# A change to a kernel

A Trainium2 kernel in Tile for eight cores. Each change is traced through the code before it is run; then its result is given, and at the end why.

## The inputs

From the reference program:

~~~python
kernel_name = 'mk_sandwich_d1_jaxref_r4_d6cbc8'
~~~

The reference program's inputs, by name, type and shape, before any split over the cores:

~~~text
L0_attn_x: bfloat16 [4, 1024, 256]
L0_attn_W_in: bfloat16 [512, 256]
L0_attn_conv_w: bfloat16 [256, 3]
L0_attn_W_x: bfloat16 [96, 256]
L0_attn_W_dt: bfloat16 [256, 64]
L0_attn_b_dt: bfloat16 [256]
L0_attn_A_log: bfloat16 [256, 16]
L0_attn_D_param: bfloat16 [256]
L0_attn_W_C: bfloat16 [256, 16]
L0_attn_W_out: bfloat16 [256, 256]
L0_ffn_gate_w: bfloat16 [8, 256]
L0_ffn_W1: bfloat16 [8, 256, 1024]
L0_ffn_b1: bfloat16 [8, 1024]
L0_ffn_W2: bfloat16 [8, 1024, 256]
L0_ffn_b2: bfloat16 [8, 256]
L0_ffn_sW1: bfloat16 [256, 1024]
L0_ffn_sb1: bfloat16 [1024]
L0_ffn_sW2: bfloat16 [1024, 256]
L0_ffn_sb2: bfloat16 [256]
~~~

## The kernel

This version passes the check below.

~~~python
from concourse import mybir
import concourse.bass as bass
from concourse.replica_groups import get_hbm_peer, logical_to_physical_core_id
from concourse.kernels.custom_comms.operand import get_peer_info
from concourse.libnrt import PhysicalAddress
F32 = mybir.dt.float32
BF = mybir.dt.bfloat16
ALU = mybir.AluOpType
AF = mybir.ActivationFunctionType
POOL = mybir.EngineType.Pool
ENG = mybir.EngineType
T, D, N, R, H, F, E = 1024, 256, 16, 64, 256, 1024, 8
L = 512
NCH = T // L
HL = L // 2
TB = HL // 128
C = 96
EPS = 1e-5
DTEPS = 1e-5
def input_shard_spec():
    return {
        "L0_attn_x": (("core_a", "core_b"), None, None),
        "L0_attn_W_dt": ("hbm", None),
        "L0_attn_b_dt": ("hbm",),
        "L0_attn_A_log": ("hbm", None),
        "L0_attn_D_param": ("hbm",),
        "L0_attn_W_C": ("hbm", None),
    }
def rank_pa(arm, r):
    base = arm.logical - arm.logical % 8
    phys = logical_to_physical_core_id(base + r, arm.node_id_4)
    return PhysicalAddress.from_phys(phys % 128, node_id=arm.node_id_4)
def kernel(tc, ins, outs):
    nc = tc.nc
    from contextlib import ExitStack
    with ExitStack() as ctx:
        _body(ctx, tc, nc, ins, outs)
def _body(ctx, tc, nc, ins, outs):
    I = lambda n: ins["L0_attn_" + n]
    G = lambda n: ins["L0_ffn_" + n]
    V, S, P_, PE = nc.vector, nc.scalar, nc.gpsimd, nc.tensor
    cst = ctx.enter_context(tc.sbuf_pool(name="cst", bufs=1))
    drm = ctx.enter_context(tc.tile_pool(name="drm", bufs=1, space=bass.MemoryType.DRAM))
    wk = ctx.enter_context(tc.sbuf_pool(name="wk", bufs=2))
    ps = ctx.enter_context(tc.psum_pool(name="ps", bufs=1))
    def psum(tag, shape, dt=F32):
        return ps.tile(shape, dt, name=tag, tag=tag, bufs={"w": 4, "bx": 2, "ss": 1, "acc": 1}[tag])
    spid = nc.sync.partition_id()
    sh = spid % 2
    x = I("x")[0]
    xt = wk.tile([128, 8, D], BF, name="xt", tag="p4", bufs=4)
    xv = x.rearrange("(j p) d -> p j d", p=128)
    nc.sync.dma_start(out=xt[:, 0:3], in_=xv[:, 0:3])
    nc.scalar.dma_start(out=xt[:, 3:5], in_=xv[:, 3:5])
    win = cst.tile([128, 4, D], BF, name="win")
    Win = I("W_in")
    cw = cst.tile([128, 2, 3], BF, name="cw")
    wxd = cst.tile([64, D], BF, name="wxd")
    wxb = cst.tile([16, D], BF, name="wxb")
    wxc = cst.tile([16, D], BF, name="wxc")
    wdt = cst.tile([128, R], BF, name="wdt")
    wc = cst.tile([128, N], BF, name="wc")
    vec = cst.tile([128, 2], BF, name="vec")
    alog = cst.tile([128, N], BF, name="alog")
    gw = cst.tile([8, H], BF, name="gw")
    nc.sync.dma_start(out=cw[:], in_=I("conv_w").rearrange("(k p) j -> p k j", p=128))
    nc.scalar.dma_start(out=win[:], in_=Win.rearrange("(k p) d -> p k d", p=128))
    wout = cst.tile([128, 2, D], BF, name="wout")
    nc.scalar.dma_start(out=wout[:], in_=I("W_out").rearrange("(k p) d -> p k d", p=128))
    nc.scalar.dma_start(out=alog[:], in_=I("A_log")[:, :])
    nc.sync.dma_start(out=wdt[:], in_=I("W_dt")[:, :])
    nc.sync.dma_start(out=wc[:], in_=I("W_C")[:, :])
    nc.sync.dma_start(out=wxd[:], in_=I("W_x")[0:64, :])
    nc.scalar.dma_start(out=wxb[:], in_=I("W_x")[64:80, :])
    nc.sync.dma_start(out=wxc[:], in_=I("W_x")[80:96, :])
    nc.sync.dma_start(out=gw[:], in_=G("gate_w")[:, :])
    with nc.allow_non_contiguous_dma(reason="per-partition vectors"):
        nc.sync.dma_start(out=vec[:, 0:1], in_=I("b_dt")[:].rearrange("(p o) -> p o", o=1))
        nc.sync.dma_start(out=vec[:, 1:2], in_=I("D_param")[:].rearrange("(p o) -> p o", o=1))
    nc.sync.dma_start(out=xt[:, 5:8], in_=xv[:, 5:8])
    xres = cst.tile([128, NCH, TB, D], BF, name="xres")
    for c in range(NCH):
        nc.sync.dma_start(
            out=xres[:, c],
            in_=x[bass.ds(sh * HL + c * L, HL), :].rearrange("(j p) d -> p j d", p=128))
    yr = cst.tile([128, NCH, HL], BF, name="yr")
    b1 = cst.tile([8, E, 128], BF, name="b1")
    nc.sync.dma_start(out=b1[:], in_=G("b1").rearrange("e (k f) -> k e f", k=8))
    sb1 = cst.tile([8, 128], BF, name="sb1")
    nc.sync.dma_start(out=sb1[:], in_=G("sb1").rearrange("(k f) -> k f", k=8))
    b2 = cst.tile([8, H], BF, name="b2")
    nc.sync.dma_start(out=b2[0:8], in_=G("b2")[:, :])
    sb2 = cst.tile([1, H], BF, name="sb2")
    nc.sync.dma_start(out=sb2[:], in_=G("sb2").rearrange("(o f) -> o f", o=1))
    sw1 = cst.tile([128, 2, F], BF, name="sw1")
    nc.sync.dma_start(out=sw1[:], in_=G("sW1").rearrange("(k p) f -> p k f", p=128))
    sw2 = cst.tile([128, 8, H], BF, name="sw2")
    nc.sync.dma_start(out=sw2[:], in_=G("sW2").rearrange("(k p) f -> p k f", p=128))
    big = drm.tile([NCH, 128, 8, TB, D], BF, name="big")
    w1 = cst.tile([128, E, 2, F], BF, name="w1")
    w2 = cst.tile([128, E, 8, H], BF, name="w2")
    def load_experts(es, after=None):
        for e in es:
            for dst, src in ((w1[:, e], G("W1")[e].rearrange("(k p) f -> p k f", p=128)),
                             (w2[:, e], G("W2")[e].rearrange("(k p) f -> p k f", p=128))):
                d = nc.sync.dma_start(out=dst, in_=src)
                if after is not None:
                    tc.add_manual_dep(d.ins, after.ins.name,
                                      mybir.DependencyInfo(mybir.DependencyClass.Sync, mybir.DependencyReason.DATA),
                                      reason="keeps the queues free for the exchange")
    load_experts(range(4))
    ident = cst.tile([128, 128], BF, name="ident")
    xnT = wk.tile([128, 2, T + 2], BF, name="xnT", tag="xnT", bufs=1)
    mhalf = cst.tile([128, 8], F32, name="mhalf")
    tri = cst.tile([128, 128], BF, name="tri")
    ones = cst.tile([128, 128], BF, name="ones")
    io = cst.tile([128, C], F32, name="io")
    iob = cst.tile([128, C], BF, name="iob")
    sl = cst.tile([128, N], BF, name="sl")
    mv = cst.tile([128, 8, 2], F32, name="mv")
    rs = cst.tile([128, 8], F32, name="rs")
    cwf = cst.tile([128, 2, 3], F32, name="cwf")
    dg = cst.tile([128, 2, 3, 128], BF, name="dg")
    wcv = wk.tile([128, 2, 2, 3, 128], BF, name="wcv", tag="Pm", bufs=1)
    wdtT = cst.tile([64, 128], BF, name="wdtT")
    wcT = cst.tile([16, 128], BF, name="wcT")
    wbg = cst.tile([128, 48], BF, name="wbg")
    wbT = wbg[:, 0:32].rearrange("p (k n) -> p k n", k=2)
    gT = wbg[:, 32:48].rearrange("p (k n) -> p k n", k=2)
    wdc = cst.tile([128, 2, 2, 128], BF, name="wdc")
    vecf = cst.tile([128, 2], F32, name="vecf")
    xs = cst.tile([128, 2, T], BF, name="xs")
    sp = cst.tile([128, T], F32, name="sp")
    sz = cst.tile([128, NCH, TB, D], BF, name="sz")
    wzT = cst.tile([128, 2, D], BF, name="wzT")
    woT = cst.tile([128, 2, D], BF, name="woT")
    gsn = cst.tile([128, 8], F32, name="gsn")
    bT = cst.tile([128, 72], F32, name="bT")
    sb1T = bT[:, 64:72]
    def ln_stats(in_ap, mv_ap):
        st = wk.tile([128, 6], F32, name="st", tag="st", bufs=8)
        V.bn_stats(out=st[:], in_=in_ap)
        V.bn_aggr(out=mv_ap, in_=st[:])
    def rstd(out_ap, var_ap, eps=EPS):
        w = out_ap.shape[1]
        ve = wk.tile([128, 8], F32, name="ve", tag="ve", bufs=4)
        P_.tensor_scalar(out=ve[:, 0:w], in0=var_ap, scalar1=eps, scalar2=None, op0=ALU.add)
        P_.tensor_tensor(out=out_ap, in0=ve[:, 0:w], in1=mhalf[:, 0:w], op=ALU.pow)
    def attn_xn(lo_, hi_):
        for j in range(lo_, hi_):
            V.tensor_scalar(out=xt[:, j], in0=xt[:, j], scalar1=mv[:, j, 0:1], scalar2=rs[:, j:j + 1],
                            op0=ALU.subtract, op1=ALU.mult)
    def attn_tr(lo_, hi_, copy=None):
        j = lo_
        while j < hi_:
            w = min(2, hi_ - j)
            pt = psum("w", [128, 2, 256])
            for hb in range(2):
                for i in range(w):
                    PE.matmul(pt[:, hb, i * 128:(i + 1) * 128], xt[:, j + i, hb * 128:(hb + 1) * 128], ident[:],
                              start=True, stop=True)
            (copy or S.copy)(xnT[:, :, 1 + j * 128:1 + (j + w) * 128], pt[:, :, 0:w * 128])
            j += w
    na = cst.tile([128, N], F32, name="na")
    nab = cst.tile([128, N], F32, name="nab")
    def xs_mm(pt, c, k, lo_=0, hi_=6):
        for i in range(lo_, hi_):
            hb, j = i // 3, i % 3
            PE.matmul(pt[:], wcv[:, hb, k, j], xnT[:, hb, c * L + j:c * L + j + L], start=i == 0, stop=i == 5)
    def tanh_(pt):
        e_ = wk.tile([128, 512], F32, name="sil", tag="f2k", bufs=4)
        S.activation(e_[:], pt[:], AF.Tanh)
        return e_
    def silu_mult(out, pt, e_):
        V.scalar_tensor_tensor(out=out, in0=e_, scalar=1.0, in1=pt, op0=ALU.add, op1=ALU.mult)
    def dt_mm(c):
        pt = psum("w", [128, 512])
        for k in range(2):
            PE.matmul(pt[:], wdc[:, k, 0], xs[:, k, c * L:(c + 1) * L], start=k == 0, stop=k == 1)
        return pt
    def tr_weight(src, dst, sc):
        pt = psum("bx", [128, 512])
        for hb in range(2):
            for k in range(2):
                PE.matmul(pt[:, hb * 256 + k * 128:hb * 256 + (k + 1) * 128], src(k, hb), ident[:], start=True, stop=True)
        return lambda: S.activation(dst[:], pt[:].rearrange("p (h e) -> p h e", h=2), AF.Copy, scale=sc)
    def z_mm(c):
        pt = psum("w", [128, 512])
        for tb in range(TB):
            for hb in range(2):
                PE.matmul(pt[:, tb * 256:(tb + 1) * 256],
                          xnT[:, hb, bass.ds(ph * HL + (1 + c * L + tb * 128), 128)],
                          wzT[:, hb], start=hb == 0, stop=hb == 1)
        return pt
    out_v = outs[0].rearrange("b (c h j p) d -> p b h c j d", c=NCH, h=2, p=128)
    out_w = outs[0].rearrange("b (c q p) d -> p b c q d", c=NCH, p=128)
    Ans = {}
    Us = {}
    def exps(c, lo_=0, hi_=N):
        for n in range(lo_, hi_):
            An = Ans[c, n] = wk.tile([128, L], F32, name="An", tag="An", bufs=16)
            S.activation(An[:], sp[:, c * L:(c + 1) * L], AF.Exp, bias=nab[:, n:n + 1], scale=na[:, n:n + 1])
    def prep_b(c):
        pt = psum("w", [128, 512])
        for q in range(L // 128):
            for k in range(2):
                PE.matmul(pt[:, q * 16:(q + 1) * 16], xs[:, k, c * L + q * 128:c * L + (q + 1) * 128], wbT[:, k],
                          start=k == 0, stop=k == 1)
        return pt
    def prep_b2(c, pt):
        bt = wk.tile([128, L // 128, N], BF, name="bt", tag="bt", bufs=2)
        V.tensor_copy(bt[:], pt[:, 0:(L // 128) * 16].rearrange("p (q n) -> p q n", n=N))
        Us[c, "bt"] = bt
    def prep_u(c):
        u = wk.tile([128, L], BF, name="u", tag="u", bufs=1)
        V.scalar_tensor_tensor(out=u[:], in0=sp[:, c * L:(c + 1) * L], scalar=DTEPS, in1=xs[:, bass.ds(vh, 1), c * L:(c + 1) * L].rearrange("p o t -> p (o t)"),
                               op0=ALU.add, op1=ALU.mult)
        pt = psum("w", [128, 512])
        for q in range(L // 128):
            PE.matmul(pt[:, q * 128:(q + 1) * 128], u[:, q * 128:(q + 1) * 128], ident[:], start=True, stop=True)
        uT = wk.tile([128, L // 128, 128], BF, name="uT", tag="uT", bufs=2)
        Us[c, "uT"] = uT
        (V.tensor_copy if c == 0 else S.copy)(uT[:], pt[:].rearrange("p (q d) -> p q d", d=128))
    def prep_c(c):
        pt = psum("w", [128, 512])
        for k in range(2):
            PE.matmul(pt[:], wdc[:, k, 1], xs[:, k, c * L:(c + 1) * L], start=k == 0, stop=k == 1)
        cb = wk.tile([128, L], BF, name="cb", tag="cb", bufs=2)
        S.copy(cb[:], pt[:])
        Us[c, "cb"] = cb
    def diag(c, n):
        if (c, "dg", n) in Us:
            return
        dgb = Us[c, "dg", n] = wk.tile([128, L // 128, 128], BF, name="dgb", tag="dgb", bufs=4)
        P_.affine_select(out=dgb[:], in_=Us[c, "bt"][:, :, n:n + 1].to_broadcast([128, L // 128, 128]),
                         compare_op=ALU.is_equal, fill=0.0, base=0,
                         pattern=[[0, L // 128], [-1, 128]], channel_multiplier=1)
    def heat(pt, k):
        for _ in range(k):
            PE.matmul(pt[:], ident[:], xnT[:, 0, 0:512], start=True, stop=True)
    def bx_mm(c, n, hot=None):
        diag(c, n)
        bx = Us[c, "bx", n] = psum("bx", [128, L])
        heat(bx, 1 if hot is None else hot)
        for q in range(L // 128):
            PE.matmul(bx[:, q * 128:(q + 1) * 128], Us[c, "uT"][:, q], Us[c, "dg", n][:, q], start=True, stop=True)
    def scan_pe(c, n, ss, hot=None):
        def acc():
            PE.matmul(ss[:], ident[:], Us.pop((c, "sn", n))[:], start=n == 0, stop=n == N - 1)
        if n == N - 1:
            acc()
        if n + 2 < N:
            bx_mm(c, n + 2, hot)
        elif c + 1 < NCH:
            bx_mm(c + 1, n + 2 - N, hot)
        if n < N - 1:
            acc()
    def scan_dve(c, n):
        sn = Us[c, "sn", n] = wk.tile([128, L], BF, name="sn", tag="sn", bufs=3)
        Us["last"] = V.tensor_tensor_scan(out=sn[:], data0=Ans[c, n][:], data1=Us[c, "bx", n][:],
                             initial=0.0 if c == 0 else sl[:, n:n + 1], op0=ALU.mult, op1=ALU.add)
        if n + 3 < N:
            diag(c, n + 3)
        elif c + 1 < NCH:
            diag(c + 1, n + 3 - N)
        if c + 1 < NCH:
            P_.tensor_copy(sl[:, n:n + 1], sn[:, L - 1:L])
    def scan_y(c, ss):
        cs = slice(c * L, (c + 1) * L)
        cb = Us[c, "cb"]
        t1 = wk.tile([128, L], F32, name="t1", tag="f2k", bufs=4)
        V.tensor_tensor(out=t1[:], in0=ss[:], in1=cb[:], op=ALU.mult)
        y = wk.tile([128, L], BF, name="y", tag="y", bufs=2)
        V.scalar_tensor_tensor(out=y[:], in0=xs[:, bass.ds(vh, 1), cs].rearrange("p o t -> p (o t)"), scalar=vecf[:, 1:2], in1=t1[:], op0=ALU.mult, op1=ALU.add)
        return y
    def route(c, y, st):
        x1 = wk.tile([128, TB, H], F32, name="x1", tag="x1", bufs=2)
        hi = wk.tile([128, TB, H], BF, name="hi", tag="hi", bufs=2)
        xh = wk.tile([128, TB, H], BF, name="xh", tag="xh", bufs=1)
        lo = wk.tile([128, TB, H], BF, name="lo", tag="lo", bufs=1)
        gt = wk.tile([128, TB, H], F32, name="gt", tag="f2k", bufs=4)
        mv1 = wk.tile([128, 2, TB, 2], F32, name="mv1", tag="mv1", bufs=2)
        rs1 = wk.tile([128, 2, TB], F32, name="rs1", tag="rs1", bufs=2)
        pt = psum("w", [128, 512])
        if c == 0:
            heat(pt, 4)
        for tb in range(TB):
            PE.matmul(pt[:, tb * 256:(tb + 1) * 256], y[:, bass.ds(ph * HL + tb * 128, 128)], woT[:, bass.ds(ph, 1)].rearrange("p o d -> p (o d)"), start=True, stop=False)
            PE.matmul(pt[:, tb * 256:(tb + 1) * 256], yr[:, c, tb * 128:(tb + 1) * 128], woT[:, bass.ds(1 - ph, 1)].rearrange("p o d -> p (o d)"), start=False, stop=True)
        yield "proj"
        V.tensor_tensor(out=gt[:], in0=pt[:].rearrange("p (j d) -> p j d", j=TB), in1=sz[:, c], op=ALU.mult)
        for tb in range(TB):
            ln_stats(gt[:, tb], mv1[:, 0, tb])
        rstd(rs1[:, 0], mv1[:, 0, :, 1])
        yield "ln1"
        for tb in range(TB):
            V.tensor_scalar(out=gt[:, tb], in0=gt[:, tb], scalar1=mv1[:, 0, tb, 0:1], scalar2=rs1[:, 0, tb:tb + 1],
                            op0=ALU.subtract, op1=ALU.mult)
        V.tensor_tensor(out=xh[:], in0=gt[:], in1=xres[:, c], op=ALU.add)
        V.tensor_tensor(out=x1[:], in0=gt[:], in1=xres[:, c], op=ALU.add)
        xT = wk.tile([128, 2, 2, HL], BF, name="xT", tag="xT", bufs=1)
        def transp(src, dst, hot=0):
            pt = psum("w", [128, 512])
            if c == 0:
                heat(pt, hot)
            for hb in range(2):
                for tb in range(TB):
                    o = hb * HL + tb * 128
                    PE.matmul(pt[:, o:o + 128], src[:, tb, hb * 128:(hb + 1) * 128], ident[:], start=True, stop=True)
            S.copy(dst, pt[:].rearrange("p (k t) -> p k t", k=2))
        transp(xh, xT[:, 0], 6)
        V.tensor_tensor(out=lo[:], in0=x1[:], in1=xh[:], op=ALU.subtract)
        yield "xh"
        transp(lo, xT[:, 1], 1)
        for tb in range(TB):
            ln_stats(x1[:, tb], mv1[:, 1, tb])
        rstd(rs1[:, 1], mv1[:, 1, :, 1])
        yield "lo"
        pl = psum("w", [128, 512])
        for tb in range(TB):
            i = 0
            for src in range(2):
                for hb in range(2):
                    PE.matmul(pl[:, tb * 8:(tb + 1) * 8], xT[:, src, hb, tb * 128:(tb + 1) * 128], gT[:, hb],
                              start=i == 0, stop=i == 3)
                    i += 1
        for tb in range(TB):
            V.tensor_scalar(out=hi[:, tb], in0=x1[:, tb], scalar1=mv1[:, 1, tb, 0:1], scalar2=rs1[:, 1, tb:tb + 1],
                            op0=ALU.subtract, op1=ALU.mult)
        hT = wk.tile([128, 2, HL], BF, name="hT", tag="hT", bufs=2)
        transp(hi, hT[:], 0)
        st["hT"] = hT
        lg = wk.tile([128, TB, E], F32, name="lg", tag="lg", bufs=2)
        for tb in range(TB):
            V.scalar_tensor_tensor(out=lg[:, tb], in0=gsn[:], scalar=mv1[:, 1, tb, 0:1], in1=pl[:, tb * 8:(tb + 1) * 8],
                                   op0=ALU.mult, op1=ALU.add)
        m8 = wk.tile([128, TB, 8], F32, name="m8", tag="m8", bufs=2)
        i8 = wk.tile([128, TB, 8], mybir.dt.uint16, name="i8", tag="i8", bufs=2)
        for tb in range(TB):
            V.max(out=m8[:, tb], in_=lg[:, tb])
            V.max_index(out=i8[:, tb], in_max=m8[:, tb], in_values=lg[:, tb])
        mk = wk.tile([128, 2, TB, E], F32, name="mk", tag="mk", bufs=2)
        mb = wk.tile([128, TB, E], BF, name="mb", tag="mb", bufs=2)
        V.tensor_tensor(out=mk[:], in0=io[:, 0:8].unsqueeze(1).unsqueeze(1).to_broadcast([128, 2, TB, E]),
                        in1=i8[:, :, 0:2].rearrange("p j k -> p k j").unsqueeze(3).to_broadcast([128, 2, TB, E]), op=ALU.is_equal)
        V.tensor_tensor(out=mb[:], in0=mk[:, 0], in1=mk[:, 1], op=ALU.add)
        yield "mb"
        pp = psum("w", [128, 512])
        if c == 0:
            heat(pp, 1)
        for tb in range(TB):
            PE.matmul(pp[:, tb * 8:(tb + 1) * 8], tri[:], mb[:, tb], start=True, stop=tb == 0)
            for q in range(tb):
                PE.matmul(pp[:, tb * 8:(tb + 1) * 8], ones[:], mb[:, q], start=False, stop=q == tb - 1)
        for tb in range(TB):
            PE.matmul(pp[:, TB * 8:TB * 8 + 8], ones[:], mb[:, tb], start=tb == 0, stop=tb == TB - 1)
        yield "pp"
        big_ = wk.tile([128, TB, E], F32, name="big_", tag="big_", bufs=2)
        V.tensor_scalar(out=big_[:], in0=mb[:], scalar1=-1024.0, scalar2=1024.0, op0=ALU.mult, op1=ALU.add)
        pos = wk.tile([128, TB, E], F32, name="pos", tag="pos", bufs=2)
        V.tensor_tensor(out=pos[:], in0=pp[:, 0:TB * 8].rearrange("p (j e) -> p j e", e=E), in1=big_[:], op=ALU.add)
        Pm = wk.tile([128, TB, E, C], BF, name="Pm", tag="Pm", bufs=1)
        posb = wk.tile([128, TB, E], BF, name="posb", tag="posb", bufs=2)
        V.tensor_copy(posb[:], pos[:])
        for hf in range(2):
            V.tensor_tensor(
                out=Pm[:, :, 4 * hf:4 * hf + 4], in0=iob[:].unsqueeze(1).unsqueeze(1).to_broadcast([128, TB, 4, C]),
                in1=posb[:, :, 4 * hf:4 * hf + 4].unsqueeze(3).to_broadcast([128, TB, 4, C]), op=ALU.is_equal)
        yield "pm"
        xg = wk.tile([128, 2, E, C], BF, name="xg", tag="xg", bufs=2)
        for hf in range(2):
            for hb in range(2):
                pt = psum("w", [128, 512])
                if c == 0 and hf == 0 and hb == 0:
                    heat(pt, 4)
                for tb in range(TB):
                    PE.matmul(pt[:, 0:4 * C], hi[:, tb, hb * 128:(hb + 1) * 128], Pm[:, tb, 4 * hf:4 * hf + 4],
                              start=tb == 0, stop=tb == TB - 1)
                (V.tensor_copy if hb and c else S.copy)(xg[:, hb, 4 * hf:4 * hf + 4], pt[:, 0:4 * C].rearrange("p (e c) -> p e c", e=4))
        df = wk.tile([128, TB], F32, name="df", tag="df", bufs=2)
        V.tensor_tensor(out=df[:], in0=m8[:, :, 0], in1=m8[:, :, 1], op=ALU.subtract)
        V.tensor_tensor(out=df[:], in0=df[:], in1=rs1[:, 1], op=ALU.mult)
        wa = wk.tile([128, TB, 2], F32, name="wa", tag="wa", bufs=2)
        th = wk.tile([128, TB], F32, name="th", tag="th", bufs=2)
        S.activation(th[:], df[:], AF.Tanh, scale=0.5)
        V.tensor_scalar(out=wa[:, :, 0], in0=th[:], scalar1=0.5, scalar2=0.5, op0=ALU.mult, op1=ALU.add)
        V.tensor_scalar(out=wa[:, :, 1], in0=th[:], scalar1=-0.5, scalar2=0.5, op0=ALU.mult, op1=ALU.add)
        wt = wk.tile([128, TB, E], F32, name="wt", tag="wt", bufs=2)
        wtb = wk.tile([128, TB, E], BF, name="wtb", tag="wtb", bufs=2)
        for tb in range(TB):
            V.tensor_scalar(out=mk[:, 0, tb], in0=mk[:, 0, tb], scalar1=wa[:, tb, 0:1], scalar2=None, op0=ALU.mult)
            V.scalar_tensor_tensor(out=wtb[:, tb], in0=mk[:, 1, tb], scalar=wa[:, tb, 1:2], in1=mk[:, 0, tb],
                                   op0=ALU.mult, op1=ALU.add)
        cmx = wk.tile([1, 1], mybir.dt.int32, name="cmx", tag="cmx", bufs=2)
        V.tensor_reduce(out=cmx[:], in_=pp[0:1, TB * 8:TB * 8 + 8], op=ALU.max, axis=mybir.AxisListType.X)
        st.update(x1=x1, xg=xg, Pm=Pm, wtb=wtb, hi=hi, posb=posb, cmx=cmx)
    def shared_units(c, st):
        u = []
        st["sg"] = sg = {}
        def w1u(f2):
            if f2 == 0:
                sg["t"] = wk.tile([128, 8, HL], BF, name="sg", tag="p4", bufs=4)
            pt = psum("w", [128, 512])
            for f in range(2):
                fb = 2 * f2 + f
                for hb in range(2):
                    PE.matmul(pt[:, f * HL:(f + 1) * HL], sw1[:, hb, fb * 128:(fb + 1) * 128], st["hT"][:, hb],
                              start=hb == 0, stop=hb == 1)
            for f in range(2):
                fb = 2 * f2 + f
                S.activation(sg["t"][:, fb], pt[:, f * HL:(f + 1) * HL], AF.Gelu, bias=sb1T[:, fb:fb + 1])
        def w2u(tb, fh):
            if tb == 0 and fh == 0:
                st["accp"] = psum("acc", [128, TB, H])
                PE.matmul(st["accp"][:], ones[0:1, :], sb2[:].unsqueeze(1).to_broadcast([1, TB, H]), start=True, stop=False)
            for fb in range(4 * fh, 4 * fh + 4):
                PE.matmul(st["accp"][:, tb], sg["t"][:, fb, tb * 128:(tb + 1) * 128], sw2[:, fb], start=False, stop=False)
        return ([(0.55, lambda f2=f2: w1u(f2)) for f2 in range(4)], [(0.55, lambda tb=tb, fh=fh: w2u(tb, fh)) for tb in range(TB) for fh in range(2)])
    def expert_units(c, st):
        hgs, yss = {}, {}
        def slotw():
            pw = psum("w", [128, 512])
            for e in range(E):
                for tb in range(TB):
                    PE.matmul(pw[0:C, e * 8:e * 8 + 8], st["Pm"][:, tb, e], st["wtb"][:, tb, 0:8], start=tb == 0, stop=tb == TB - 1)
            ws = st["ws"] = wk.tile([C, E * 8], F32, name="ws", tag="ws", bufs=2)
            S.copy(ws[:], pw[0:C, 0:E * 8])
        def b2u():
            pw = psum("w", [128, 512])
            for tb in range(TB):
                PE.matmul(pw[0:8, tb * 128:(tb + 1) * 128], st["wtb"][:, tb], ident[:], start=True, stop=True)
            wtT = wk.tile([8, HL], BF, name="wtT", tag="wtT", bufs=2)
            S.copy(wtT[:], pw[0:8, 0:HL])
            st["wtT"] = wtT
        def b2m():
            for tb in range(TB):
                PE.matmul(st["accp"][:, tb], st["wtT"][:, tb * 128:(tb + 1) * 128], b2[:], start=False, stop=False)
        def smu(e2):
            if e2 == 0:
                st["Sm"] = wk.tile([C, E, HL], BF, name="Sm", tag="p4", bufs=4)
            pt = psum("w", [128, 512])
            for e in range(2):
                for tb in range(TB):
                    o = e * HL + tb * 128
                    PE.matmul(pt[0:C, o:o + 128], st["Pm"][:, tb, 2 * e2 + e], ident[:], start=True, stop=True)
            (S.copy if c == 0 else V.tensor_copy)(st["Sm"][:, 2 * e2:2 * e2 + 2], pt[0:C, :].rearrange("p (e t) -> p e t", e=2))
        def A(e, f4):
            if f4 == 0:
                hgs[e] = wk.tile([128, 8, C], BF, name="hg", tag="hg", bufs=2)
            hg = hgs[e]
            pt = psum("w", [128, 512])
            pb = c == 0 and f4 == 1 and e in (2, 4, 6, 7)
            if pb:
                PE.matmul(pt[:, 0:4 * C], b1[:, e], ident[0:8, 4 * f4:4 * f4 + 4].unsqueeze(2).to_broadcast([8, 4, C]),
                          start=True, stop=False)
            for f in range(4):
                fb = 4 * f4 + f
                for hb in range(2):
                    PE.matmul(pt[:, f * C:(f + 1) * C], w1[:, e, hb, fb * 128:(fb + 1) * 128], st["xg"][:, hb, e],
                              start=hb == 0 and not pb, stop=hb == 1 and (f == 3 or not pb))
            if pb:
                S.activation(hg[:, 4 * f4:4 * f4 + 4], pt[:, 0:4 * C].rearrange("p (f c) -> p f c", f=4), AF.Gelu)
                return
            if c == 0:
                for f in range(4):
                    q = e * 8 + 4 * f4 + f
                    S.activation(hg[:, 4 * f4 + f], pt[:, f * C:(f + 1) * C], AF.Gelu, bias=bT[:, q:q + 1])
                return
            hp = wk.tile([128, 4, C], F32, name="hp", tag="f2k", bufs=4)
            V.tensor_tensor(out=hp[:], in0=pt[:, 0:4 * C].rearrange("p (f c) -> p f c", f=4), op=ALU.add,
                            in1=bT[:, e * 8 + 4 * f4:e * 8 + 4 * f4 + 4].unsqueeze(2).to_broadcast([128, 4, C]))
            S.activation(hg[:, 4 * f4:4 * f4 + 4], hp[:], AF.Gelu)
        pys = {}
        def B0(e):
            py = pys[e] = psum("w", [128, 512])
            for fb in range(4):
                PE.matmul(py[0:C, 0:H], hgs[e][:, fb], w2[:, e, fb], start=fb == 0, stop=False)
        def B(e):
            py = pys[e]
            for fb in range(4, 8):
                PE.matmul(py[0:C, 0:H], hgs[e][:, fb], w2[:, e, fb], start=False, stop=fb == 7)
            ys = yss[e] = wk.tile([C, H], BF, name="ys", tag="ys", bufs=2)
            S.activation(ys[:], py[0:C, 0:H], AF.Copy, scale=st["ws"][:, e * 9:e * 9 + 1])
        def Dm(e):
            for tb in range(TB):
                PE.matmul(st["accp"][:, tb], st["Sm"][:, e, tb * 128:(tb + 1) * 128], yss[e][:], start=False,
                          stop=e == E - 1 and tb == TB - 1)
        u = {}
        for e in range(E):
            u["A%d0" % e] = (0.45, lambda e=e: A(e, 0))
            u["A%d1" % e] = (0.45, lambda e=e: A(e, 1))
            u["b%d" % e] = (0.55, lambda e=e: B0(e))
            u["B%d" % e] = (0.55, lambda e=e: B(e))
            u["D%d" % e] = (0.3, lambda e=e: Dm(e))
        for e2 in range(4):
            u["S%d" % e2] = (0.3, lambda e2=e2: smu(e2))
        u["W"] = (0.5, slotw)
        u["T"] = (0.2, b2u)
        u["b"] = (0.2, b2m)
        u["O"] = (0.5, lambda: overflow(c, st))
        return u
    class Fill:
        def __init__(self):
            self.q = []
        def __call__(self, us):
            while self.q and us > 0.2:
                cost, fn = self.q.pop(0)
                fn()
                us -= cost
    def overflow(c, st):
        cnt = nc.values_load(st["cmx"][0:1, 0:1], min_val=0, max_val=HL)
        with tc.If(cnt > C, preferred_fallthrough_block=False):
            with tc.For_i(0, E) as e:
                for r in range(1, -(-HL // C)):
                    posr = wk.tile([128, TB], BF, name="posr", tag="posr", bufs=1)
                    V.tensor_scalar(out=posr[:].unsqueeze(2), in0=st["posb"][:, :, bass.ds(e, 1)], scalar1=float(-r * C), scalar2=None,
                                    op0=ALU.add)
                    Pr = wk.tile([128, TB, C], BF, name="Pr", tag="lo", bufs=1)
                    V.tensor_tensor(out=Pr[:], in0=iob[:].unsqueeze(1).to_broadcast([128, TB, C]),
                                    in1=posr[:].unsqueeze(2).to_broadcast([128, TB, C]), op=ALU.is_equal)
                    pt = psum("w", [128, 512])
                    for hb in range(2):
                        for tb in range(TB):
                            PE.matmul(pt[:, hb * C:(hb + 1) * C], st["hi"][:, tb, hb * 128:(hb + 1) * 128], Pr[:, tb],
                                      start=tb == 0, stop=tb == TB - 1)
                    xr = wk.tile([128, 2, C], BF, name="xr", tag="xr", bufs=1)
                    V.tensor_copy(xr[:], pt[:, 0:2 * C].rearrange("p (k c) -> p k c", k=2))
                    pt = psum("w", [128, 512])
                    for tb in range(TB):
                        PE.matmul(pt[0:C, tb * 128:(tb + 1) * 128], Pr[:, tb], ident[:], start=True, stop=True)
                    for tb in range(TB):
                        PE.matmul(pt[0:C, HL:HL + 8], Pr[:, tb], st["wtb"][:, tb], start=tb == 0, stop=tb == TB - 1)
                    Sr = wk.tile([C, HL], BF, name="Sr", tag="xh", bufs=1)
                    wr = wk.tile([C, 8], F32, name="wr", tag="wr", bufs=1)
                    V.tensor_copy(Sr[:], pt[0:C, 0:HL])
                    V.tensor_copy(wr[:], pt[0:C, HL:HL + 8])
                    wr1 = wk.tile([C, 1], F32, name="wr1", tag="wr1", bufs=1)
                    V.tensor_copy(wr1[:], wr[:, bass.ds(e, 1)])
                    hg = wk.tile([128, 8, C], BF, name="hgo", tag="hgo", bufs=1)
                    for f4 in range(2):
                        pt = psum("w", [128, 512])
                        for f in range(4):
                            fb = 4 * f4 + f
                            for hb in range(2):
                                PE.matmul(pt[:, f * C:(f + 1) * C],
                                          w1[:, bass.ds(e, 1), hb, fb * 128:(fb + 1) * 128].rearrange("p o f -> p (o f)"),
                                          xr[:, hb], start=hb == 0, stop=hb == 1)
                        hp = wk.tile([128, 4, C], F32, name="hp", tag="f2k", bufs=4)
                        V.tensor_tensor(out=hp[:], in0=pt[:, 0:4 * C].rearrange("p (f c) -> p f c", f=4), op=ALU.add,
                                        in1=bT[:, bass.ds(e * 8 + 4 * f4, 4)].unsqueeze(2).to_broadcast([128, 4, C]))
                        S.activation(hg[:, 4 * f4:4 * f4 + 4], hp[:], AF.Gelu)
                    py = psum("w", [128, 512])
                    for fb in range(8):
                        PE.matmul(py[0:C, 0:H], hg[:, fb], w2[:, bass.ds(e, 1), fb].rearrange("p o f -> p (o f)"),
                                  start=fb == 0, stop=fb == 7)
                    ys = wk.tile([C, H], BF, name="yso", tag="u", bufs=1)
                    S.activation(ys[:], py[0:C, 0:H], AF.Copy, scale=wr1[:])
                    for tb in range(TB):
                        PE.matmul(st["accp"][:, tb], Sr[:, tb * 128:(tb + 1) * 128], ys[:], start=False, stop=False)
    def final(c, st):
        x1, acc = st["x1"], [st["accp"][:, tb] for tb in range(TB)]
        mv2 = wk.tile([128, TB, 2], F32, name="mv2", tag="mv2", bufs=2)
        rs2 = wk.tile([128, TB], F32, name="rs2", tag="rs2", bufs=2)
        ob = wk.tile([128, TB, H], BF, name="ob", tag="ob", bufs=2)
        of = wk.tile([128, TB, H], F32, name="of", tag="f2k", bufs=4)
        st["ob"] = ob
        for tb in range(TB):
            ln_stats(acc[tb], mv2[:, tb])
        rstd(rs2[:], mv2[:, :, 1])
        yield
        for tb in range(TB):
            V.tensor_scalar(out=of[:, tb], in0=acc[tb], scalar1=mv2[:, tb, 0:1], scalar2=rs2[:, tb:tb + 1],
                            op0=ALU.subtract, op1=ALU.mult)
            V.tensor_tensor(out=ob[:, tb], in0=of[:, tb], in1=x1[:, tb], op=ALU.add)
    def exchange(cc, send_y, send_o):
        for arm in tc.SwitchCoreId([POOL], n=128):
            r = arm.logical % 8
            h = r & 1
            if send_y is not None:
                c, y = send_y
                p = get_hbm_peer(arm.pa)
                cc.remote_dma(yr[:, c], y[:, (1 - h) * HL:(2 - h) * HL], remote_sem=cc.sems[c], pid=p.peer_pid,
                              routing_id=p.peer_routing_id, dma_engine_mask=p.peer_dma_mask)
            if send_o is not None:
                c, ob = send_o
                sem = cc.sems[NCH + c]
                if r != 0:
                    p = get_peer_info(arm.pa, rank_pa(arm, 0))
                    cc.remote_dma(big[c, :, r], ob[:], remote_sem=sem, pid=p.peer_pid,
                                  routing_id=p.peer_routing_id, dma_engine_mask=p.peer_dma_mask)
                else:
                    tot = sum(bin(get_peer_info(rank_pa(arm, q), arm.pa).peer_dma_mask).count("1") for q in range(1, 8))
                    cc.wait_inc(sem, tot, acquire=[big[c, :, 1:]])
        if send_y is not None:
            cc.wait_inc(cc.sems[send_y[0]], 16, acquire=[yr[:, send_y[0]]])
    def final_last(c, st):
        x1, acc = st["x1"], [st["accp"][:, tb] for tb in range(TB)]
        mv2 = wk.tile([128, TB, 2], F32, name="mv2", tag="mv2", bufs=2)
        rs2 = wk.tile([128, TB], F32, name="rs2", tag="rs2", bufs=2)
        nb = wk.tile([128, 1], F32, name="nb", tag="nb", bufs=1)
        ob = st["ob"] = wk.tile([128, TB, H], BF, name="ob", tag="ob", bufs=2)
        of = wk.tile([128, TB, H], F32, name="of", tag="f2k", bufs=4)
        ln_stats(acc[0], mv2[:, 0])
        rstd(rs2[:, 0:1], mv2[:, 0:1, 1])
        ln_stats(acc[1], mv2[:, 1])
        rstd(rs2[:, 1:2], mv2[:, 1:2, 1])
        V.tensor_scalar(out=of[:, 0], in0=acc[0], scalar1=mv2[:, 0, 0:1], scalar2=rs2[:, 0:1], op0=ALU.subtract, op1=ALU.mult)
        V.tensor_tensor(out=ob[:, 0], in0=of[:, 0], in1=x1[:, 0], op=ALU.add)
        V.scalar_tensor_tensor(out=nb[:], in0=mv2[:, 1, 0:1], scalar=-1.0, in1=rs2[:, 1:2], op0=ALU.mult, op1=ALU.mult)
        S.activation(of[:, 1], acc[1], AF.Identity, bias=nb[:], scale=rs2[:, 1:2])
        yield
        V.tensor_tensor(out=ob[:, 1], in0=of[:, 1], in1=x1[:, 1], op=ALU.add)
    def send_block(cc, c, ob, tb):
        for arm in tc.SwitchCoreId([POOL], n=128):
            r = arm.logical % 8
            sem = cc.sems[NCH + c + tb]
            if r != 0:
                p = get_peer_info(arm.pa, rank_pa(arm, 0))
                cc.remote_dma(big[c, :, r, tb], ob[:, tb], remote_sem=sem, pid=p.peer_pid,
                              routing_id=p.peer_routing_id, dma_engine_mask=p.peer_dma_mask)
            else:
                tot = sum(bin(get_peer_info(rank_pa(arm, q), arm.pa).peer_dma_mask).count("1") for q in range(1, 8))
                cc.wait_inc(sem, tot, acquire=[big[c, :, 1:, tb]])
    def store_block(c, ob, tb):
        o = outs[0].rearrange("b (c h j p) d -> c j p b h d", c=NCH, h=2, p=128)[c, tb]
        v = big[c, :, :, tb].rearrange("p (b h) d -> p b h d", h=2)
        with tc.If(spid == 0):
            nc.sync.dma_start(out=o[:, 0, 0], in_=ob[:, tb])
            nc.sync.dma_start(out=o[:, :, 1], in_=v[:, :, 1])
            nc.sync.dma_start(out=o[:, 1:4, 0], in_=v[:, 1:4, 0])
    def store(c, ob):
        o = outs[0].rearrange("b (c q p) d -> c p b q d", c=NCH, p=128)[c]
        with tc.If(spid == 0):
            nc.sync.dma_start(out=o[:, 0, 0:TB], in_=ob[:])
            nc.sync.dma_start(out=o[:, 0, TB:], in_=big[c, :, 1])
            for b in range(1, 4):
                nc.sync.dma_start(out=o[:, b], in_=big[c, :, 2 * b:2 * b + 2].rearrange("p h j d -> p (h j) d"))
    with tc.manual_schedule(engines={ENG.PE, ENG.Activation, ENG.DVE, ENG.Pool}):
        warm = wk.tile([128, 512], BF, name="warm", tag="y", bufs=2)
        V.memset(warm[:], 0.5)
        vh = nc.vector.partition_id() % 2
        ph = nc.tensor.partition_id() % 2
        wps = psum("acc", [128, 512])
        def warmup(k):
            for i in range(k):
                PE.matmul(wps[:], warm[:, 0:128], warm[:], start=True, stop=True)
        warmup(12)
        P_.memset(ident[:], 1.0)
        P_.affine_select(out=ident[:], in_=ident[:], compare_op=ALU.is_equal, fill=0.0, base=0,
                         pattern=[[-1, 128]], channel_multiplier=1)
        P_.memset(xnT[:, :, 0:1], 0.0)
        P_.memset(xnT[:, :, T + 1:T + 2], 0.0)
        P_.memset(mhalf[:], -0.5)
        P_.memset(ones[:], 1.0)
        P_.memset(tri[:], 1.0)
        P_.affine_select(out=tri[:], in_=tri[:], compare_op=ALU.is_gt, fill=0.0, base=0,
                         pattern=[[1, 128]], channel_multiplier=-1)
        P_.iota(io[:], [[1, C]], base=0, channel_multiplier=0, allow_small_or_imprecise_dtypes=True)
        P_.tensor_copy(iob[:], io[:])
        S.preload_act_table_set("exp_and_others")
        S.activation(na[:], alog[:], AF.Exp)
        S.preload_act_table_set("silu_and_others")
        for j in range(3):
            ln_stats(xt[:, j], mv[:, j])
        rstd(rs[:, 0:3], mv[:, 0:3, 1])
        for j in range(3, 5):
            ln_stats(xt[:, j], mv[:, j])
        rstd(rs[:, 3:5], mv[:, 3:5, 1])
        V.tensor_copy(cwf[:], cw[:])
        def wconv(k):
            for j in range(3):
                V.tensor_scalar(out=dg[:, k, j], in0=ident[:], scalar1=cwf[:, k, j:j + 1], scalar2=0.5, op0=ALU.mult, op1=ALU.mult)
        def wconv_mm(k):
            for hb in range(2):
                pt = psum("w", [128, 512])
                PE.matmul(pt[:, 0:384], win[:, k, hb * 128:(hb + 1) * 128], dg[:, k], start=True, stop=True)
                S.copy(wcv[:, hb, k], pt[:, 0:384].rearrange("p (j e) -> p j e", j=3))
        wconv(0)
        attn_xn(0, 5)
        wconv(1)
        for j in range(5, 8):
            ln_stats(xt[:, j], mv[:, j])
        rstd(rs[:, 5:8], mv[:, 5:8, 1])
        ev_z = tr_weight(lambda k, hb: win[:, 2 + k, hb * 128:(hb + 1) * 128], wzT, 0.5)
        ev_o = tr_weight(lambda k, hb: wout[:, k, hb * 128:(hb + 1) * 128], woT, 1.0)
        wconv_mm(0)
        warmup(1)
        attn_tr(0, 5)
        wconv_mm(1)
        warmup(2)
        ptw = psum("w", [128, 512])
        PE.matmul(ptw[0:64, 0:128], wdt[:], ident[:], start=True, stop=True)
        PE.matmul(ptw[0:16, 128:256], wc[:], ident[:], start=True, stop=True)
        PE.matmul(ptw[:, 256:272], wxb[:, 0:128], ident[0:16, 0:16], start=True, stop=True)
        PE.matmul(ptw[:, 272:288], wxb[:, 128:256], ident[0:16, 0:16], start=True, stop=True)
        PE.matmul(ptw[:, 288:296], gw[:, 0:128], ident[0:8, 0:8], start=True, stop=True)
        PE.matmul(ptw[:, 296:304], gw[:, 128:256], ident[0:8, 0:8], start=True, stop=True)
        S.copy(wdtT[:], ptw[0:64, 0:128])
        S.copy(wcT[:], ptw[0:16, 128:256])
        S.copy(wbg[:], ptw[:, 256:304])
        pts = [psum("w", [128, 512]) for _ in range(2)]
        xs_mm(pts[0], 0, 0)
        ev_z()
        S.activation(xs[:, 0, 0:L], pts[0][:], AF.Silu, scale=2.0)
        ev_o()
        ptw = psum("w", [128, 512])
        for k in range(2):
            PE.matmul(ptw[:, k * 256:k * 256 + 128], wxd[:, k * 128:(k + 1) * 128], wdtT[:], start=True, stop=True)
            PE.matmul(ptw[:, k * 256 + 128:k * 256 + 256], wxc[:, k * 128:(k + 1) * 128], wcT[:], start=True, stop=True)
        xs_mm(pts[1], 0, 1)
        V.tensor_copy(wdc[:], ptw[:].rearrange("p (k j d) -> p k j d", k=2, j=2))
        V.tensor_copy(vecf[:], vec[:])
        V.tensor_scalar(out=na[:], in0=na[:], scalar1=-1.0, scalar2=None, op0=ALU.mult)
        V.tensor_scalar(out=nab[:], in0=na[:], scalar1=DTEPS, scalar2=None, op0=ALU.mult)
        attn_xn(5, 8)
        attn_tr(5, 8, V.tensor_copy)
        S.activation(xs[:, 1, 0:L], pts[1][:], AF.Silu, scale=2.0)
        S.preload_act_table_set("softplus")
        pt = dt_mm(0)
        S.activation(sp[:, 0:L], pt[:], AF.Softplus, bias=vecf[:, 0:1])
        S.preload_act_table_set("exp_and_others")
        prep_b2(0, prep_b(0))
        for n in range(3):
            diag(0, n)
        prep_u(0)
        exps(0, 0, 5)
        bx_mm(0, 0)
        bx_mm(0, 1)
        xs1 = [psum("w", [128, 512]) for _ in range(2)]
        ss = psum("ss", [128, L])
        for n in range(N):
            scan_dve(0, n)
            scan_pe(0, n, ss, 0 if n < 7 else 1)
            if n < 6:
                xs_mm(xs1[n // 3], 1, n // 3, 2 * (n % 3), 2 * (n % 3) + 2)
            if n == 1:
                exps(0, 5, 7)
            if n == 2:
                e0 = tanh_(xs1[0])
                exps(0, 7, 9)
                pt = psum("w", [128, 512])
                PE.matmul(pt[:, 64:72], sb1[:], ident[0:8, 0:8], start=True, stop=True)
                for e in range(E):
                    PE.matmul(pt[:, e * 8:(e + 1) * 8], b1[:, e], ident[0:8, 0:8], start=True, stop=True)
                for hb in range(2):
                    PE.matmul(pt[:, 72:80], ones[:], gT[:, hb], start=hb == 0, stop=hb == 1)
                S.copy(bT[:], pt[:, 0:72])
                S.activation(gsn[:], pt[:, 72:80], AF.Copy, scale=-1.0)
            if n == 5:
                silu_mult(xs[:, 0, L:2 * L], xs1[0][:], e0[:])
                e1 = tanh_(xs1[1])
                exps(0, 9, 10)
                ptz0 = z_mm(0)
                ez0 = tanh_(ptz0)
                exps(0, 10, 16)
            if n == 7:
                silu_mult(xs[:, 1, L:2 * L], xs1[1][:], e1[:])
                ptd = dt_mm(1)
                S.preload_act_table_set("softplus")
                S.activation(sp[:, L:2 * L], ptd[:], AF.Softplus, bias=vecf[:, 0:1])
                S.preload_act_table_set("exp_and_others")
                ptb = prep_b(1)
            if n == 8:
                silu_mult(sz[:, 0], ptz0[:].rearrange("p (j d) -> p j d", j=TB), ez0[:].rearrange("p (j d) -> p j d", j=TB))
            if n == 9:
                prep_b2(1, ptb)
                prep_c(0)
            if n == 11:
                cc = ctx.enter_context(
                    tc.collective(replica_groups=[list(range(8))], shared_outs=[yr[:], big[:]], sems=2 * NCH + 1))
            if n == 13:
                prep_u(1)
                exps(1, 0, 6)
        y0 = scan_y(0, ss)
        diag(1, 3)
        exchange(cc, (0, y0), None)
        f0, f1 = {}, {}
        ss1 = psum("ss", [128, L])
        fill = Fill()
        pend = []
        nx = [0]
        def flush(hot=None):
            while pend:
                scan_pe(1, pend.pop(0), ss1, hot)
        def scans(k):
            for _ in range(k):
                if nx[0] < N:
                    scan_dve(1, nx[0])
                    pend.append(nx[0])
                    nx[0] += 1
        scans(1)
        load_experts(range(4, E), after=Us["last"])
        scans(1)
        exps(1, 6, 16)
        nsc = {"proj": 0, "ln1": 1, "xh": 0, "lo": 1, "mb": 0, "pp": 0, "pm": 2}
        u0, u1 = expert_units(0, f0), expert_units(1, f1)
        sa0, sb0 = shared_units(0, f0)
        sa1, sb1_ = shared_units(1, f1)
        def pick(u, o):
            return [u[k] for k in o.split()]
        for lab in route(0, y0, f0):
            flush()
            scans(nsc[lab])
            if lab == "lo":
                ptz1 = z_mm(1)
                ez1 = tanh_(ptz1)
            if lab == "xh":
                S.preload_act_table_set("gelu_and_others")
            if lab == "pp":
                for _, fn in sa0[0:3]:
                    fn()
            if lab == "pm":
                silu_mult(sz[:, 1], ptz1[:].rearrange("p (j d) -> p j d", j=TB), ez1[:].rearrange("p (j d) -> p j d", j=TB))
        rest = "S0 b0 B0 A20 A21 S1 S2 S3 b1 B1 D0"
        for e in range(3, E):
            rest += " A%d0 A%d1 b%d B%d D%d" % (e, e, e - 1, e - 1, e - 2)
        fill.q = pick(u0, "A00 A01") + sa0[3:] + pick(u0, "A10 A11 W T") + sb0 + pick(u0, "b " + rest + " b7 B7") + sa1[0:1] + pick(u0, "D6") + sa1[1:2] + pick(u0, "D7")
        fill(0.9)
        flush(0)
        while nx[0] < N:
            scans(1)
            fill(0.5)
            flush(0)
            if nx[0] == 10:
                prep_c(1)
        y1 = scan_y(1, ss1)
        exchange(cc, (1, y1), None)
        fill(2.0)
        overflow(0, f0)
        fl = {"proj": 0, "ln1": 4.3, "xh": 1.0, "lo": 2.4, "mb": 1.1, "pp": 0, "pm": 1.8}
        for lab in route(1, y1, f1):
            fill(fl[lab])
        fill(100)
        fin = final(0, f0)
        next(fin)
        for _, fn in pick(u1, "A00 A01"):
            fn()
        next(fin, None)
        fill.q = sa1[2:4] + pick(u1, "W T A10 A11") + sb1_ + pick(u1, "b O " + rest + " b7 B7 D6 D7")
        exchange(cc, None, (0, f0["ob"]))
        fill(100)
        fin = final_last(1, f1)
        next(fin)
        send_block(cc, 1, f1["ob"], 0)
        for _ in fin:
            pass
    store(0, f0["ob"])
    store_block(1, f1["ob"], 0)
    send_block(cc, 1, f1["ob"], 1)
    store_block(1, f1["ob"], 1)
~~~

## The check

Each version is built for the chip and then run in the instruction-level simulator with its race detector on. The run must end, and the outputs must be finite and agree with the reference within bounds. A version can fail by a data race, a semaphore race, a deadlock, NaN or inf, wrong values, a read of memory that it has not written, or a refusal by the build. The simulator fills memory that was never written with NaN and refuses most reads of bytes that still belong to an earlier tile. Tile gives a tile its slot at its first write; tiles of one tag take their slots in the order in which the code first writes them, while other ready work may be reordered; a deadlock over slots is found when the kernel is built.

## Change 1, to the kernel above

~~~diff
--- before.py
+++ after.py
@@ -449,7 +449,7 @@
                 hgs[e] = wk.tile([128, 8, C], BF, name="hg", tag="hg", bufs=2)
             hg = hgs[e]
             pt = psum("w", [128, 512])
-            pb = c == 0 and f4 == 1 and e in (2, 4, 6, 7)
+            pb = f4 == 1 and (e < 2 if c else e >= 2)
             if pb:
                 PE.matmul(pt[:, 0:4 * C], b1[:, e], ident[0:8, 4 * f4:4 * f4 + 4].unsqueeze(2).to_broadcast([8, 4, C]),
                           start=True, stop=False)
@@ -461,7 +461,7 @@
             if pb:
                 S.activation(hg[:, 4 * f4:4 * f4 + 4], pt[:, 0:4 * C].rearrange("p (f c) -> p f c", f=4), AF.Gelu)
                 return
-            if c == 0:
+            if c == 0 or e < 2:
                 for f in range(4):
                     q = e * 8 + 4 * f4 + f
                     S.activation(hg[:, 4 * f4 + f], pt[:, f * C:(f + 1) * C], AF.Gelu, bias=bT[:, q:q + 1])
@@ -539,16 +539,15 @@
                     hg = wk.tile([128, 8, C], BF, name="hgo", tag="hgo", bufs=1)
                     for f4 in range(2):
                         pt = psum("w", [128, 512])
+                        PE.matmul(pt[:, 0:4 * C], b1[:, bass.ds(e, 1)].rearrange("p o f -> p (o f)"),
+                                  ident[0:8, 4 * f4:4 * f4 + 4].unsqueeze(2).to_broadcast([8, 4, C]), start=True, stop=False)
                         for f in range(4):
                             fb = 4 * f4 + f
                             for hb in range(2):
                                 PE.matmul(pt[:, f * C:(f + 1) * C],
                                           w1[:, bass.ds(e, 1), hb, fb * 128:(fb + 1) * 128].rearrange("p o f -> p (o f)"),
-                                          xr[:, hb], start=hb == 0, stop=hb == 1)
-                        hp = wk.tile([128, 4, C], F32, name="hp", tag="f2k", bufs=4)
-                        V.tensor_tensor(out=hp[:], in0=pt[:, 0:4 * C].rearrange("p (f c) -> p f c", f=4), op=ALU.add,
-                                        in1=bT[:, bass.ds(e * 8 + 4 * f4, 4)].unsqueeze(2).to_broadcast([128, 4, C]))
-                        S.activation(hg[:, 4 * f4:4 * f4 + 4], hp[:], AF.Gelu)
+                                          xr[:, hb], start=False, stop=hb == 1 and f == 3)
+                        S.activation(hg[:, 4 * f4:4 * f4 + 4], pt[:, 0:4 * C].rearrange("p (f c) -> p f c", f=4), AF.Gelu)
                     py = psum("w", [128, 512])
                     for fb in range(8):
                         PE.matmul(py[0:C, 0:H], hg[:, fb], w2[:, bass.ds(e, 1), fb].rearrange("p o f -> p (o f)"),
@@ -807,26 +806,28 @@
             if lab == "xh":
                 S.preload_act_table_set("gelu_and_others")
             if lab == "pp":
-                for _, fn in sa0[0:3]:
+                prep_c(1)
+                for _, fn in sa0[0:2]:
                     fn()
             if lab == "pm":
                 silu_mult(sz[:, 1], ptz1[:].rearrange("p (j d) -> p j d", j=TB), ez1[:].rearrange("p (j d) -> p j d", j=TB))
         rest = "S0 b0 B0 A20 A21 S1 S2 S3 b1 B1 D0"
         for e in range(3, E):
             rest += " A%d0 A%d1 b%d B%d D%d" % (e, e, e - 1, e - 1, e - 2)
-        fill.q = pick(u0, "A00 A01") + sa0[3:] + pick(u0, "A10 A11 W T") + sb0 + pick(u0, "b " + rest + " b7 B7") + sa1[0:1] + pick(u0, "D6") + sa1[1:2] + pick(u0, "D7")
+        q0 = sa0[2:4] + pick(u0, "A00 A01 A10 A11 W T S0 S1 b0 B0 A20 A21 S2 S3 b1 B1") + sb0[0:1] + pick(u0, "A30")
+        q0 += sb0[1:2] + pick(u0, "A31") + sb0[2:4] + pick(u0, "b O D0 b2 B2 D1")
+        for e in range(4, E):
+            q0 += pick(u0, "A%d0 A%d1 b%d B%d D%d" % (e, e, e - 1, e - 1, e - 2))
+        fill.q = q0 + pick(u0, "b7 B7") + sa1[0:1] + pick(u0, "D6") + sa1[1:2] + pick(u0, "D7")
         fill(0.9)
         flush(0)
         while nx[0] < N:
             scans(1)
             fill(0.5)
             flush(0)
-            if nx[0] == 10:
-                prep_c(1)
         y1 = scan_y(1, ss1)
         exchange(cc, (1, y1), None)
         fill(2.0)
-        overflow(0, f0)
         fl = {"proj": 0, "ln1": 4.3, "xh": 1.0, "lo": 2.4, "mb": 1.1, "pp": 0, "pm": 1.8}
         for lab in route(1, y1, f1):
             fill(fl[lab])
@@ -836,7 +837,7 @@
         for _, fn in pick(u1, "A00 A01"):
             fn()
         next(fin, None)
-        fill.q = sa1[2:4] + pick(u1, "W T A10 A11") + sb1_ + pick(u1, "b O " + rest + " b7 B7 D6 D7")
+        fill.q = sa1[2:3] + pick(u1, "A10 A11") + sa1[3:4] + pick(u1, "W T") + sb1_ + pick(u1, "b O " + rest + " b7 B7 D6 D7")
         exchange(cc, None, (0, f0["ob"]))
         fill(100)
         fin = final_last(1, f1)
~~~

### Trace

1. Hunks in order.
   - `pb` becomes `f4 == 1 and (e < 2 if c else e >= 2)`: tiles `b1`, `ident`, PSUM "w".
   - The branch `if c == 0 or e < 2`: per-f Gelu with bias from `bT`, for c=1 and e 0, 1 as well.
   - In `overflow`, the bias comes from a K=8 matmul with `b1[:, bass.ds(e, 1)]`; the `hp` tile (tag "f2k") and the DVE add go.
   - At "pp" of route(0), `prep_c(1)` replaces `sa0[2]`; the later `prep_c(1)` at `nx[0] == 10` goes.
   - The chunk-0 queue is reordered and now holds `O`; the plain `overflow(0, f0)` goes.
   - The chunk-1 queue moves `sa1[3]` and `W T` after `A10 A11`.

2. Does each A unit still add its bias once? c=0: e 0 and 1 take `bias=bT[:, q:q + 1]` in both halves; e 2..7 take it at f4=0 and the matmul at f4=1. c=1: e 0 and 1 take the bias at f4=0 and the matmul at f4=1; e 2..7 use `hp`. The matmul gives out[m, f, c] = b1[4*f4+f, m], because column 4*f4+f of `ident[0:8]` selects that row. `b1` is [8, E, 128] with `e (k f) -> k e f`, so row k is feature block k. Every case has exactly one bias.

3. Do the accumulate flags hold? The bias matmul starts over columns 0:384, and the eight matmuls after it have start false, since `hb == 0 and not pb` is false. They add where the bits are set. The Trainium skill says a `first_mm` clears the bits of the whole bank, and only one start stands here. 384 fp32 is 1536 bytes, one bank. The stop comes at f=3, hb=1.

4. The overflow matmul: `b1[:, bass.ds(e, 1)]` is [8, 1, 128], flattened to [8, 128]. TensorE reads it from SBUF with partitions 0:8, matching `ident[0:8, ...]`. The register e already feeds a TensorE operand in `w1[:, bass.ds(e, 1), hb, ...]`. Flags: bias starts, all others `start=False`, stop at f=3 and hb=1. For f4=1 the columns 4:8 are chosen. Gelu reads `pt` on ScalarE from PSUM, which is allowed. The bias is right for both halves.

5. `prep_c(1)` at "pp". It reads `xs[:, k, 512:1024]`, written by the two `silu_mult` calls at n=5 and n=7 of the first scan loop, and `wdc`, written earlier. `cb` has two buffers: chunk 0 and this one. `scan_y(1, ss1)` reads `Us[1, "cb"]` later. Can the "w" slots lock up? Live there: `ptz1` (read by `silu_mult` at "pm") and `pp` (read by `pos` and by the last `tensor_reduce`). Two slots remain for the `prep_c` tile and the two `sa0` tiles; the first frees at `S.copy(cb[:], pt[:])`, the others at the Gelus, all on ScalarE and not waiting on DVE work behind them. Closed.

6. When does each chunk-0 unit run? `nx` before the loop: 2 + (1 + 1 + 2) = 6, so ten trips remain. `fill(0.9)` pops 0.55 twice: `sa0[2:4]`. Trips with 0.5: A00, A01, A10, A11, W, then T and S0 (0.2 leaves 0.3), S1, b0, B0, A20. `fill(2.0)` pops A21, S2, S3, b1, B1 (0.45+0.3+0.3+0.55+0.55). Route(1) "proj" fills 0. "ln1" fills 4.3: sb0[0], A30, sb0[1], A31, sb0[2], sb0[3], b, then O with about 1.0 left, then D0, with 0.2 left at the border. So O runs at "ln1" of route(1), not before it.

7. Are the producers in order? W before B0, T before `b`, S0..S3 before any D. sb0[0] opens `accp` with start over the whole tile before sb0[1..3], `b`, O and D0. `sb0[1]` reads sg blocks 4..7, done by `sa0[2:4]`. O reads `posb`, `hi`, `wtb`, `cmx` of f0, all set when route(0) ended. O adds to `accp` with start and stop false; D7 closes the group. Closed.

8. Rings of two. hg: A00, A10; A20 reuses hg0 after B0; A30 reuses hg1 after B1; A40 reuses hg2, and `b2 B2` stand before A40. ys: B0, B1, then B2 needs ys0, whose reader D0 stands just before ("O D0 b2 B2 D1"); B3 needs ys1 and D1 precedes it. For e=7: A70 A71 b6 B6 D5, then b7 B7 needs ys5, read by D5. All hold.

9. O inside route(1): which tags collide? `Pr` shares "lo", `Sr` shares "xh", both bufs=1, and route(1) has already called `tile()` for `xh` and `lo`. Does that hold the slot? The slot is given at first write, and route(1) writes `xh` only after the "ln1" yield, and `lo` after that. The earlier users are `xh` and `lo` of route(0), whose last readers, `transp` and the subtract, were issued long before. So the order of first writes is route(0), O, route(1), with no tile live across O in either tag. "u" was last used by `prep_u(1)`. Closed.

10. Other tiles open across O include `gt` of route(1) in "f2k", `mv1`, `rs1`. O no longer takes "f2k". The proj `pt` was read by the multiply before "ln1", and `b`, B1 and A31 leave no "w" tile unread by an issued reader; `pys` has no open entry, because b1 B1 are done and b2 comes later. So all four "w" slots can free before the block. At most one or two are needed at once inside it.

11. Does a chunk-1 unit run too early? After O come D0, b2, B2, D1 and four groups of 2.3, then b7 B7: about 12.0 before `sa1[0]`. The fills left in route(1) sum to about 0.5+1.0+2.4+1.1+1.8 = 6.8, plus small overshoots. `sa1[0]`, which needs `f1["hT"]`, is reached only in `fill(100)` after route(1). `Pm` of chunk 1 (bufs=1) is written after "pp"; the queued readers of chunk 0's `Pm`, slotw and S0..S3, are all issued before route(1). Closed.

12. "p4": xt, sg0, Sm0, sg1, Sm1 with four slots; Sm1 takes xt's, long dead. sg0 first written at "pp", Sm0 in the loop, sg1 after B7: order kept.

13. Chunk-1 queue: A00 A01 run before it, then sa1[2], A10 A11, sa1[3], W, T, sb1_, b, O, rest. sb1_ needs sg blocks 4..7 after sa1[3]: yes. b0 B0 come before A20 in `rest`; W before B0. `accp` of chunk 1 opens after `next(fin, None)` issued the reads of chunk 0. Closed.

14. Removed lines: `overflow(0, f0)` carried its own register load, which moves with O; no semaphore was tied to its place. The exchange of y1 is issued before `fill(2.0)`, so O stays behind it as before. Every core takes the same path through O unless its count exceeds 96, and the block has no remote traffic. The loops over e read `w1` and `w2` of experts 4..7, whose loads depend only on a scan already issued.

15. Weighing: nothing found fails. The riskiest new access is `Sr` and `Pr` in the middle of route(1); the line that closes it is that `V.tensor_tensor(out=xh[:], ...)` stands after `yield "ln1"`, so the slot is free when O runs. The remaining risk is the conditional block now standing inside a route. Forecast: a pass.

Verdict before the run: it passes the check (chance of passing: 84 in 100).

### Result

The version passed the check.

## Why change 1 passed

A near version deadlocked:

~~~text
concourse.bass_interp.DeadlockException: Deadlock detected!
Tile hp_1616 (needed by I-1571, BassTileConditionalBlock from kernel.py::512) is waiting for a slot of tag 'f2k' of pool 'wk' (bufs=4); only 1 of that tag's slots is held (by gt_1494), but this control-flow block can't start until as many are free as its body uses.
If the tiles on a line above must be live at the same time, raise bufs= for their tag or give some of them another tag.
Core 0, ins I-1704, InstMatmult from kernel.py::486 deadlocked waiting for instruction I-1702, InstMatmult from kernel.py::559 to start in instruction I-1704
[cut]
~~~

From that version to this one:

~~~diff
--- before.py
+++ after.py
@@ -540,4 +540,6 @@
                     for f4 in range(2):
                         pt = psum("w", [128, 512])
+                        PE.matmul(pt[:, 0:4 * C], b1[:, bass.ds(e, 1)].rearrange("p o f -> p (o f)"),
+                                  ident[0:8, 4 * f4:4 * f4 + 4].unsqueeze(2).to_broadcast([8, 4, C]), start=True, stop=False)
                         for f in range(4):
                             fb = 4 * f4 + f
@@ -545,9 +547,6 @@
                                 PE.matmul(pt[:, f * C:(f + 1) * C],
                                           w1[:, bass.ds(e, 1), hb, fb * 128:(fb + 1) * 128].rearrange("p o f -> p (o f)"),
-                                          xr[:, hb], start=hb == 0, stop=hb == 1)
-                        hp = wk.tile([128, 4, C], F32, name="hp", tag="f2k", bufs=4)
-                        V.tensor_tensor(out=hp[:], in0=pt[:, 0:4 * C].rearrange("p (f c) -> p f c", f=4), op=ALU.add,
-                                        in1=bT[:, bass.ds(e * 8 + 4 * f4, 4)].unsqueeze(2).to_broadcast([128, 4, C]))
-                        S.activation(hg[:, 4 * f4:4 * f4 + 4], hp[:], AF.Gelu)
+                                          xr[:, hb], start=False, stop=hb == 1 and f == 3)
+                        S.activation(hg[:, 4 * f4:4 * f4 + 4], pt[:, 0:4 * C].rearrange("p (f c) -> p f c", f=4), AF.Gelu)
                     py = psum("w", [128, 512])
                     for fb in range(8):
~~~

The risky edit is moving `O` into chunk 0's queue. The passing kernel ran `overflow(0, f0)` before `route(1, y1, f1)` began. Counted by unit costs, `O` now runs in `fill(4.3)` after `yield "ln1"`. There `gt`, tag "f2k" with four slots, is still needed: its normalisation and both adds with `xres` come after that yield.

The near version kept `hp` in the overflow body. `range(1, -(-HL // C))` gives r = 1 and 2, and each has two `f4` halves, so four `hp` tiles are traced. Its message says the conditional block "can't start until as many are free as its body uses", with one slot "held (by gt_1494)". Four are wanted and three are free. `gt` could be released only by DVE work written after the block, which `tc.manual_schedule` keeps behind it, so the wait never ends; the engine pair the message prints, I-1704 and I-1702, is likely a consequence.

The deciding rule comes from the message. The passing version replaces the DVE add with a K=8 matmul, `b1[:, bass.ds(e, 1)]` against `ident`, and Gelu reads `pt` directly. The body then takes no "f2k" slot. The sum stays right: the bias matmul alone has `start=True`, and every later one has `start=False` in the same 1536 bytes. Chunk 1's `O` runs after its route, when its `gt` is finished.

On a chip. No chip run of this version is shown, and a pass in the simulator leaves that open.

The trace in hindsight. The forecast was right. Step 10 decided it: it set `gt` of route(1) in "f2k" beside "O no longer takes "f2k"", the fact on which the near version turns. Steps 3 and 4 closed the replacement bias, and step 6 placed `O` correctly at "ln1". There is a gap: step 10 did not state that a block needs the slots for the tiles its body itself allocates free before it starts, and step 15 ranked `Sr` and `Pr` above this risk. Step 10's "At most one or two are needed at once inside it" counts "w" by liveness; by the message's rule the body, which traces ten "w" tiles, may ask for all four slots, which the same step had found free. The result settles for this check the doubts over the block inside a route and over the slot orders; overflow counts above 96 are not shown by it.

To carry over. When a conditional block moves to a point inside another routine's tile lifetimes, count per tag the slots for the tiles its body itself allocates, at most `bufs`, against the slots still free there, since the message shows the block waits for all of them before it starts.
